# A change to a kernel

A Trainium2 kernel in raw Bass. Each change is traced through the code before it is run; then its result is given, and at the end why.

## The inputs

From the reference program:

~~~python
kernel_name = 'mk_metaformer_d4_conv_nchw128_r4_93643e'
~~~

The reference program's inputs, by name, type and shape:

~~~text
x: float32 [8, 32, 16, 16]
L0_conv_Wq: float32 [32, 32]
L0_conv_bq: float32 [32]
L0_conv_Wk: float32 [32, 32]
L0_conv_bk: float32 [32]
L0_conv_Wv: float32 [32, 32]
L0_conv_bv: float32 [32]
L0_ffn_router_w: float32 [32, 8]
L0_ffn_router_b: float32 [8]
L0_ffn_expert_w: float32 [8, 32, 32]
L0_ffn_expert_b: float32 [8, 32]
L1_conv_W: float32 [32, 32, 3, 3]
L1_ffn_gate_w: float32 [16, 32]
L1_ffn_gate_b: float32 [16]
L1_ffn_weight1: float32 [16, 33, 128]
L1_ffn_weight2: float32 [16, 129, 32]
L2_conv_Wv: float32 [32, 32]
L2_conv_bv: float32 [32]
L2_conv_Wom: float32 [32, 108]
L2_conv_bom: float32 [108]
L2_conv_Wo: float32 [32, 32]
L2_conv_gamma: float32 [32]
L2_conv_beta: float32 [32]
L2_conv_Wc: float32 [32, 32]
L2_ffn_router_w: float32 [32, 8]
L2_ffn_router_b: float32 [8]
L2_ffn_expert_w: float32 [8, 32, 32]
L2_ffn_expert_b: float32 [8, 32]
L3_conv_Wk: float32 [32, 32]
L3_conv_bk: float32 [32]
L3_conv_Wq: float32 [32, 32]
L3_conv_bq: float32 [32]
L3_conv_Wv: float32 [32, 32]
L3_conv_bv: float32 [32]
L3_conv_Wu: float32 [32, 32]
L3_conv_bu: float32 [32]
L3_conv_pos_enc: float32 [4, 3969]
L3_ffn_gate_w: float32 [16, 32]
L3_ffn_gate_b: float32 [16]
L3_ffn_weight1: float32 [16, 33, 128]
L3_ffn_weight2: float32 [16, 129, 32]
~~~

## The kernel

This version passes the check below. Parts that the changes do not touch are left out, as marked.

~~~python
import concourse.bass as bass
from concourse import mybir
from contextlib import ExitStack
B, C, HH, WW = 8, 32, 16, 16
NPIX = HH * WW
P = 128
B4 = P // C
NBH = B // B4
NT = B * NPIX // P
F = NT * C
E8 = 8
E16, HID = 16, 128
HEADS, HC = 4, 8
G, CG, K9 = 4, 8, 9
NA, NR = 2, 9
GP = G // 2
PADW = HH + 2
KG = K9 * G
COLS = 2 * CG * NR
HYN = KG * NR
TRIO = 3 * GP * COLS
PRN = 3 * TRIO
# ... lines 23 to 31 left out
NORM_BANKS = (7, 3, 1, 5, 5, 5, 1, 5)
FILL_BN = 6
FILL_TAIL = 22
FILL_KEYS = (3, 3)
FILL_GATES = 11
# ... lines 37 to 50 stand in the diff
        out[name] = at
        at += n
    return out, at
# ... lines 54 to 66 stand in the diff
           ("gamma", 1), ("beta", 1), ("wc", 128),
           ("r1", 32), ("rb1", E8), ("ew1", B4 * 256), ("eb1", 512)]
WC, NWC = columns(WC_SPEC)
WD_SPEC = [("q1", 128), ("k1", 128), ("v1", 128), ("bq1", 1), ("bk1", 1), ("bv1", 32), ("u1", 128),
           ("bu1", 32), ("rel", 2 * HEADS * NPIX),
           ("gw1", 256), ("gb1", 1), ("w11", E16 * HID), ("w21", E16 * C), ("b21", E16)]
WD, NWD = columns(WD_SPEC)
def metaformer(nc, x_in, cst_in, wa_in, wb_in, wc_in, wd_in, out):
    fp32 = mybir.dt.float32
    ALU, ACT, AX = mybir.AluOpType, mybir.ActivationFunctionType, mybir.AxisListType
    with ExitStack() as ctx:
        widths = {}
        def sb(name, cols, parts=P):
            t = ctx.enter_context(nc.sbuf_tensor(name, [parts, cols], fp32))
            widths[name] = cols
            return t
        def view(t, col, dims, p0=0, n=P):
            if isinstance(t, tuple):
                t, first = t
                col = first + col
            if isinstance(t, Bank):
                t, col = psum, t.at + col
            w = t.shape[1]
            return bass.AP(t, p0 * w + col, [[w, n]] + [list(d) for d in dims])
        sem = lambda name: ctx.enter_context(nc.semaphore(name))
# ... lines 92 to 98 stand in the diff
        mx, nm, rs, den, e0 = (sb(n, 64) for n in ("mx", "nm", "rs", "den", "e0"))
        bqh = sb("bqh", HEADS)
        spare = sb("spare", 32)
# ... lines 102 to 110 stand in the diff
        ACC, D2 = sb("ACC", F), sb("D2", F)
        w2s, wsd = sb("w2s", 1), sb("wsd", 1)
        PB, MK, GX = sb("PB", NPIX), sb("MK", NPIX), sb("GX", NPIX)
        top8 = sb("top8", 8)
        GT = sb("GT", NPIX)
        HB, HT, PA = (QC, 0), (QC, F), (QC, 2 * F)
        OC = sb("OC", P, C)
        OB = sb("OB", B * C)
        c1, c2 = sb("c1", 4), sb("c2", 4)
# ... lines 120 to 126 stand in the diff
        HY = sb("HY", 2 * 2 * HYN)
        PRD = sb("PRD", 2 * PRN)
        SMT = sb("SMT", F)
# ... lines 130 to 135 stand in the diff
                self.at = 512 * i
            def __getitem__(self, key):
                rows, cols = key
                first = cols.start or 0
                return psum[rows, self.at + first:self.at + (512 if cols.stop is None else cols.stop)]
        bank = [Bank(i) for i in range(8)]
# ... lines 142 to 145 left out
        def cv(name, n, c=0, p0=0, np_=P):
            return cst[p0:p0 + np_, CST[name] + c:CST[name] + c + n]
        ident = cv("ident", 128)
        head_s = sem("head_loaded")
        x_in_s, cst_s, wa_s, wb_s, wc_s, wd_s, out_s = (
            sem(n) for n in ("x_loaded", "cst_loaded", "wa_loaded", "wb_loaded", "wc_loaded", "wd_loaded", "stored"))
        dve_chain, pool_set, km_clear = sem("dve_chain"), sem("pool_set"), sem("km_clear")
        x_turned, x_ready = sem("x_turned"), sem("x_ready")
        var_ready, sd_ready, xn_ready, xn_turned, xnc_ready = (
            sem(n) for n in ("var_ready", "sd_ready", "xn_ready", "xn_turned", "xnc_ready"))
        q_done, k_done, v_done, qc_ready, keys_ready, vt_ready, bqh_ready = (
            sem(n) for n in ("q_done", "k_done", "v_done", "qc_ready", "keys_ready", "vt_ready", "bqh_ready"))
        act_keys_ready = sem("act_keys_ready")
        scored, nm_ready, p_ready, pt_done, pts_ready, av_done = (
            sem(n) for n in ("scored", "nm_ready", "p_ready", "pt_done", "pts_ready", "av_done"))
        yg_ready, yg_turned = sem("yg_ready"), sem("yg_turned")
        kc_ready, vm_ready, scored3, nm3_ready, p3_ready, pt3_done, pts3_dve, pts3_act = (
            sem(n) for n in ("kc_ready", "vm_ready", "scored3", "nm3_ready", "p3_ready", "pt3_done", "pts3_dve", "pts3_act"))
        av3_done, yv_ready, yv_turned = (sem(n) for n in ("av3_done", "yv_ready", "yv_turned"))
        pad_asked, pad_ready = sem("pad_asked"), sem("pad_ready")
        att_ready, att_turned, attc_ready, u_done = (
            sem(n) for n in ("att_ready", "att_turned", "attc_ready", "u_done"))
        routed, gate_ready, ex_ready, expert_done, expert_used = (
            sem(n) for n in ("routed", "gate_ready", "ex_ready", "expert_done", "expert_used"))
        halved = sem("halved")
# ... lines 171 to 178 stand in the diff
        ec_logits, ec_max, ec_exp, g_ready, g_turned, gt_ready, pooled, pa_ready = (
            sem(n) for n in ("ec_logits", "ec_max", "ec_exp", "g_ready", "g_turned", "gt_ready", "pooled", "pa_ready"))
        h_done, h_ready, o_done, oc_ready, oc_turned, ob_ready, ec_out = (
            sem(n) for n in ("h_done", "h_ready", "o_done", "oc_ready", "oc_turned", "ob_ready", "ec_out"))
        om_done, om_used, val_done, val_used, lxa_ready, xw_ready, lxa_clear = (
            sem(n) for n in ("om_done", "om_used", "val_done", "val_used", "lxa_ready", "xw_ready", "lxa_clear"))
        def pointed(turn, b):
            return 3 * turn + (1 if b == 0 else 2 if b < B4 else 3)
        t_done, lxt_ready, sel_done, abs_done, hat_ready, dy_ready, hy_abs, hy_ready, hym_ready, prod_done, prod_used = (
            sem(n) for n in ("t_done", "lxt_ready", "sel_done", "abs_done", "hat_ready", "dy_ready", "hy_abs", "hy_ready",
                             "hym_ready", "prod_done", "prod_used"))
        paired = sem("paired")
        smp_ready, smp_turned, sc_ready, mean_done, mean_ready, sum_ready, sum_done, cen_ready, sq_ready, sq_done, bn_ready, dc_ready = (
            sem(n) for n in ("smp_ready", "smp_turned", "sc_ready", "mean_done", "mean_ready", "sum_ready", "sum_done", "cen_ready",
                             "sq_ready", "sq_done", "bn_ready", "dc_ready"))
# ... lines 194 to 199 stand in the diff
        @block.sync
        def _(sp):
            for bh in range(NBH):
                sp.dma_start(XC[:, bh * NPIX:(bh + 1) * NPIX],
# ... lines 204 to 211 stand in the diff
                sp.dma_start(out[bh * B4:(bh + 1) * B4].rearrange("b c y x -> (b c) (y x)"),
                             XC[:, bh * NPIX:(bh + 1) * NPIX]).then_inc(out_s, 16)
            sp.wait_ge(out_s, 16 * NBH)
        @block.gpsimd
        def _(pool):
            def ones_row(turn):
                pool.memset(view(PA, 0, [[1, F]], n=C), 0.0).then_inc(pa_set, 1)
# ... lines 219 to 227 stand in the diff
            by_trio = lambda t, col: view(t, col, [[NR, 3], [3 * NR, 3 * G], [1, NR]])
            by_point = lambda t, n: view(t, n * KG, [[3 * G, 3], [1, 3 * G], [0, NR]])
            def rows_off(turn, b):
                i = B * turn + b
                pool.wait_ge(lxa_ready, pointed(turn, b))
# ... lines 233 to 243 left out
            def pairs(turn, b, half):
                i = B * turn + b
                pool.wait_ge(prod_used, IMQ * i + 3 + half)
                first, second = (view(prd(i, half), t * TRIO, [[1, TRIO]]) for t in range(2))
                pool.tensor_tensor(second, second, first, ALU.add).then_inc(paired, 1)
            def last(turn, b, half):
                i = B * turn + b
                pool.wait_ge(prod_used, IMQ * i + 5 + half)
                pool.wait_ge(paired, 4 * i + 1 + half)
                second, third = (view(prd(i, half), t * TRIO, [[1, TRIO // GP]]) for t in (1, 2))
                pool.tensor_tensor(second, second, third, ALU.add).then_inc(paired, 1)
            def top2(turn):
                for s in range(NT // 2):
                    pool.wait_ge(expert_used, turn * 8 + s + 1)
                    first, last = (view(PR, (s % 3) * 512 + o, [[256, 2], [E8, C], [1, E8 // 2]]) for o in (0, E8 // 2))
                    pool.tensor_tensor(first, first, last, ALU.add).then_inc(halved, 1)
                    if s == 4:
                        pool.wait_ge(bias_ready, turn + 1)
# ... lines 262 to 291 stand in the diff
                for b in range(B):
                    if b + 1 < B:
                        rows_off(turn, b + 1)
                    pairs(turn, b, 0)
                    if b + 1 < B:
# ... lines 297 to 301 left out
            pool.memset(view(VM, 0, [[1, HEADS * F]]), 0.0).then_inc(km_clear, 1)
            top2(1)
            pool.wait_ge(scored3, 4 * GROUPS3)
            ones_row(1)
        @block.scalar
        def _(act):
            tables = [0]
# ... lines 309 to 331 stand in the diff
                act.wait_ge(km_clear, clear)
                act.wait_ge(k_done, clear)
                for bh in range(NBH):
                    for b4 in range(B4 - ACT_KEYS[clear - 1], B4):
                        act.activation(view(KM, (bh * B4 + b4) * NPIX, [[1, NPIX]], C * b4, C),
                                       view(bank[0], bh * NPIX, [[1, NPIX]], C * b4, C), ACT.Identity,
                                       bias=view(w, bias, [[1, 1]], C * b4, C)).then_inc(act_keys_ready, 1)
            def attend(first, steps):
                for s in range(first, first + steps + 4):
                    if s < first + steps:
                        act.wait_ge(nm_ready, s + 1)
                        for j in range(2):
                            u = 2 * (s - first) + j
                            at = (s % 3) * 512 + j * 256
                            ins = act.activation(SM[:, at:at + 256], SM[:, at:at + 256], ACT.Exp, scale=-1.0,
                                                 bias=nm[:, u:u + 1], accum_out=rs[:, u:u + 1])
                        ins.then_inc(p_ready, 1)
                    if s - 4 >= first and s % 4 == 3:
                        gr = s // 4 - 1
                        act.wait_ge(av_done, gr + 1)
                        act.activation(view(YG, (gr - first // 4) * NPIX, [[1, NPIX]]), bank[1 + 2 * (gr % 2)][:, 0:NPIX],
                                       ACT.Copy).then_inc(yg_ready, 1)
            def top2(turn):
# ... lines 355 to 359 left out
                act.activation(SQ[:, :], bank[7][:, :], ACT.Copy).then_inc(bias_ready, 1)
            def expert_choice(turn):
                act.wait_ge(ec_max, turn + 1)
                act.activation(PB[:, :], MK[:, :], ACT.Exp, bias=nm[:, 0:1], accum_out=rs[:, 0:1]).then_inc(ec_exp, 1)
                table(ACT.Gelu)
                act.wait_ge(g_turned, turn + 1)
                act.activation(GT[:, :], bank[2][:, 0:NPIX], ACT.Copy).then_inc(gt_ready, 1)
                act.wait_ge(pooled, turn + 1)
                act.wait_ge(pa_set, 2 * turn + 1)
                act.activation(view(PA, 0, [[1, B], [C, E16]], n=C), view(bank[3], 0, [[E16, B], [1, E16]], n=C),
                               ACT.Copy).then_inc(pa_ready, 1)
                act.wait_ge(h_done, turn + 1)
                act.activation(view(HB, 0, [[1, F]]), bank[4][:, :], ACT.Gelu).then_inc(h_ready, 1)
                act.wait_ge(h_turned, turn + 1)
                act.activation(view(HT, 0, [[1, F]]), bank[6][:, :], ACT.Copy).then_inc(ht_ready, 1)
            act.dma_start(cst[:, 0:HEAD], cst_in[:, 0:HEAD]).then_inc(head_s, 16)
# ... lines 376 to 380 left out
            act.activation(QC[:, 0:F], bank[1][:, :], ACT.Identity, bias=wa[:, WA["bq0"]:WA["bq0"] + 1]).then_inc(qc_ready, 1)
            keys(wa, WA["bk0"], 1)
            attend(0, 8)
            act.wait_ge(pad_asked, 1)
# ... lines 385 to 408 stand in the diff
            norm(3, "eps5", then=ACT.Exp)
            expert_choice(0)
            norm(4, "eps6")
            def points_out(i):
                act.wait_ge(t_done, i + 1)
                after(act, sel_done, 9 * (i - 1))
                act.activation(view(LXT, i % 2 * NPIX, [[1, NPIX]], n=LXW), bank[7][0:LXW, 0:NPIX],
                               ACT.Copy).then_inc(lxt_ready, 1)
            def rows_hat(i):
                hy = view(HY, i % 2 * 2 * HYN, [[1, 2 * HYN]])
                act.wait_ge(dy_ready, i + 1)
                act.activation(hy, hy, ACT.Abs).then_inc(hy_abs, 1)
                act.wait_ge(hy_abs, i + 1)
                act.activation(hy, hy, ACT.Relu, scale=-1.0, bias=cv("one", 1)).then_inc(hy_ready, 1)
            def hats(i, t):
# ... lines 424 to 426 left out
                for quad in range(3):
                    act.wait_ge(sel_done, 9 * i + 3 * t + quad + 1)
                    act.activation(view(HX, hx + quad * NPIX, [[1, NPIX]]), bank[4 + quad][:, 0:NPIX], ACT.Abs,
                                   bias=cv("mx", 1)).then_inc(abs_done, 1)
                act.wait_ge(abs_done, 9 * i + 3 * t + 3)
                act.activation(view(HX, hx, [[1, 3 * NPIX]]), view(HX, hx, [[1, 3 * NPIX]]), ACT.Relu, scale=-1.0,
                               bias=cv("one", 1)).then_inc(hat_ready, 1)
            def deform(turn, src, src_ready, count):
# ... lines 435 to 461 left out
                if turn == 0:
                    act.activation(YC[:, :], ACC[:, :], ACT.Relu, scale=c1[:, 2:3],
                                   bias=wc[:, WC["beta"]:WC["beta"] + 1]).then_inc(dc_ready, 1)
# ... lines 465 to 472 left out
            def heads(h):
                act.activation(QC[:, h * F:(h + 1) * F], bank[7][:, :], ACT.Identity, scale=cv("hm", 1, h),
                               bias=bqh[:, h:h + 1]).then_inc(qc_ready, 1)
            def probabilities(s):
                act.wait_ge(nm3_ready, s + 1)
                for j in range(2):
                    u, at = 2 * s + j, s % 6 * 512 + j * 256
                    ins = act.activation(view(SM3, at, [[1, 256]]), view(SM3, at, [[1, 256]]), ACT.Exp, scale=-1.0,
                                         bias=nm[:, u:u + 1], accum_out=rs[:, u:u + 1])
# ... lines 482 to 503 left out
        def _(dve):
            links = [0]
            def link(ins):
                links[0] += 1
                ins.then_inc(dve_chain, 1)
                dve.wait_ge(dve_chain, links[0])
# ... lines 510 to 513 left out
            def norm(n):
                half = NT // 2
                of = lambda t, bh: view(t, bh * NPIX, [[C, half], [1, C]])
                per_tile = lambda t, bh: view(t, bh * half, [[1, half], [0, C]])
                one = lambda t, bh: t[:, bh * half:(bh + 1) * half]
                steps = (lambda bh: dve.tensor_reduce(one(s16, bh), of(XT, bh), AX.X, ALU.add),
                         lambda bh: dve.tensor_scalar(one(mean, bh), one(s16, bh), 1.0 / C, None, ALU.mult),
                         lambda bh: dve.tensor_tensor(of(XN, bh), of(XT, bh), per_tile(mean, bh), ALU.subtract),
                         lambda bh: dve.tensor_tensor(of(SQ, bh), of(XN, bh), of(XN, bh), ALU.mult),
                         lambda bh: dve.tensor_reduce(one(var, bh), of(SQ, bh), AX.X, ALU.add))
                for k, step in enumerate(steps):
                    for bh in range(NBH):
                        if k:
                            dve.wait_ge(dve_chain, links[0] - 1)
                        ins = step(bh)
                        if k < len(steps) - 1:
                            links[0] += 1
                            ins.then_inc(dve_chain, 1)
                        else:
                            ins.then_inc(var_ready, 1)
                            if bh == 0:
                                dve.wait_ge(dve_chain, links[0])
                for bh in range(NBH):
                    dve.wait_ge(sd_ready, NBH * n + bh + 1)
                    link(dve.reciprocal(one(rstd, bh), one(sd, bh)))
                    dve.tensor_tensor(of(XN, bh), of(XN, bh), per_tile(rstd, bh), ALU.mult).then_inc(xn_ready, 1)
                dve.wait_ge(xn_ready, NBH * (n + 1))
# ... lines 541 to 571 left out
            def top2(turn, rb, w):
                by_e = lambda t: view(t, 0, [[E8, NT], [1, E8]])
                one = lambda t: view(t, 0, [[1, NT], [0, E8]])
# ... lines 575 to 614 left out
                link(dve.tensor_scalar(MK[:, :], bank[1][:, 0:NPIX], w[:, at["gb"]:at["gb"] + 1], None, ALU.add))
# ... lines 616 to 658 left out
            dve.wait_ge(wb_s, 16)
            link(dve.tensor_tensor(view(RINGS, 0, [[1, 288]]), wb[:, WB["wf"]:WB["wf"] + 288],
                                   wb[:, WB["wf"]:WB["wf"] + 288], ALU.mult))
            link(dve.tensor_reduce(w2s[:, :], view(RINGS, 0, [[1, 288]]), AX.X, ALU.add))
            link(dve.tensor_tensor(view(RINGS, 0, [[C, 9], [1, C]]), view(wb, WB["wf"], [[C, 9], [1, C]]),
                                   view(cst, CST["dtaps"], [[1, 9], [0, C]]), ALU.mult))
# ... lines 665 to 697 stand in the diff
            norm(4)
            dve.wait_ge(wc_s, 16)
            link(dve.tensor_tensor(view(base, 0, [[3 * KG, 2], [1, 3 * KG]]), view(cst, CST["geo"], [[3 * KG, 2], [1, 3 * KG]]),
                                   view(wc, WC["bom"], [[0, 2], [1, 3 * KG]]), ALU.add))
            def offsets(turn, n):
                half = n % 2
                bk, col, b, count = ((bank[4 + half], 0, 0, 1), (bank[half], 3 * KG, 1, B4 - 1), (bank[half], 0, B4, B4))[n // 2]
                dve.wait_ge(om_done, 6 * turn + n + 1)
                dve.tensor_tensor(view(OM, (2 * b + half) * KG, [[2 * B * KG, 3], [2 * KG, count], [1, KG]]),
                                  view(bk, col, [[KG, 3], [3 * KG, count], [1, KG]]),
                                  view(base, half * 3 * KG, [[KG, 3], [0, count], [1, KG]]), ALU.add).then_inc(om_used, 1)
                dve.wait_ge(om_used, 6 * turn + n + 1)
            def points(b, count):
# ... lines 711 to 718 left out
                dve.scalar_tensor_tensor(lxa[1], twelves(AM), BIG, twelves(LX), ALU.mult, ALU.add).then_inc(lxa_ready, 1)
            def values(turn, bh):
                dve.wait_ge(val_done, NBH * turn + bh + 1)
                dve.tensor_tensor(view(VB, bh * B4 * COLS, [[NR, VALS], [1, NR]]), view(bank[2], 0, [[1, VALS], [VALS, NR]]),
                                  view(wc, WC["bval"], [[1, VALS], [0, NR]]), ALU.add).then_inc(val_used, 1)
# ... lines 724 to 732 left out
            def sums(i, half, part):
                bh, b4 = divmod(i % B, B4)
                at = bh * NPIX + half * P + b4 * C
                if part == 2:
                    dve.wait_ge(paired, 4 * i + 3 + half)
                    ins = dve.tensor_reduce(view(SMT, at, [[1, C // 2]]),
                                            view(prd(i, half), TRIO, [[3 * NR, C // 2], [1, 3 * NR]]), AX.X, ALU.add)
                    if half:
                        ins.then_inc(smp_ready, 1)
                    return
                c = C // 2 + part * (C // 4)
                dve.wait_ge(prod_used, IMQ * i + 5 + half)
                dve.wait_ge(paired, 4 * i + 1 + half)
                dve.tensor_reduce(view(SMT, at + c, [[1, C // 4]]),
                                  view(prd(i, half), TRIO + c * 3 * NR, [[3 * NR, C // 4], [TRIO, 2], [1, 3 * NR]]), AX.XY,
                                  ALU.add)
# ... lines 749 to 814 left out
            def weights(s):
# ... lines 816 to 845 left out
        def _(pe):
            def turn4(dst, src, s):
                for g in range(4):
                    ins = pe.transpose(dst[:, g * P:(g + 1) * P], src[:, g * P:(g + 1) * P], ident)
                ins.then_inc(s, 1)
            def keep_warm(bk, count):
                for _ in range(count):
                    pe.matmul(bk[:, 0:P], ident, ident, start=True, stop=True)
            def norm(n):
                keep_warm(bank[NORM_BANKS[n]], FILL[n])
                for bh in range(NBH):
                    pe.wait_ge(xn_ready, NBH * n + bh + 1)
                    for half in range(2):
                        g = 2 * bh + half
                        ins = pe.transpose(bank[NORM_BANKS[n] if bh else 0][:, half * P:(half + 1) * P],
                                           XN[:, g * P:(g + 1) * P], ident)
                    ins.then_inc(xn_turned, 1)
            def w_(t, at, n=P, p0=0, np_=P):
                return t[p0:p0 + np_, at:at + n]
# ... lines 865 to 922 left out
            def top2(turn, w, at, nx):
# ... lines 924 to 928 left out
                for s in range(NT // 2):
                    after(pe, expert_used, 8 * turn + s - 3)
                    bk = bank[2 + s % 4]
# ... lines 932 to 944 left out
            def expert_choice(turn, w, at, nx):
# ... lines 946 to 965 left out
                for e in range(E16):
                    q, j = divmod(e, 4)
                    ins = pe.matmul(bank[4][C * j:C * (j + 1), q * HID:(q + 1) * HID], view(PA, e * C, [[1, C]], n=C + 1),
                                    w[0:C + 1, at["w1"] + e * HID:at["w1"] + (e + 1) * HID], start=True, stop=True,
                                    skip_group_check=True)
# ... lines 971 to 981 left out
                pe.transpose(bank[6][:, 0:C], OC[:, :], cst[0:C, CST["ident"]:CST["ident"] + C]).then_inc(oc_turned, 1)
# ... lines 983 to 996 left out
            pe.wait_ge(yg_ready, 2)
            for g in range(4):
                ins = pe.transpose(bank[0][:, g * P:(g + 1) * P], view(YG, g * P, [[1, P]]), ident)
            ins.then_inc(yg_turned, 1)
# ... lines 1001 to 1039 stand in the diff
            pe.wait_ge(wc_s, 16)
            def turn_points(turn, b):
                i = B * turn + b
                pe.wait_ge(lxa_ready, pointed(turn, b))
                after(pe, lxt_ready, i)
# ... lines 1045 to 1215 left out
def _constants(np):
    c = np.zeros((P, NCST), np.float32)
    def put(name, a):
        c[:, CST[name]:CST[name] + a.shape[1]] = a
# ... lines 1220 to 1222 left out
    ky, kx = pix // WW, pix % WW
    for half in range(2):
# ... lines 1225 to 1238 left out
    put("hm", (p[:, None] % C // HC == np.arange(HEADS)) * np.float32(HC ** -0.5))
    put("mx", -(p[:, None] % WW))
    row, col = p[:, None] % 32, np.arange(3 * P)[None]
    put("select", (row // 8 == col // P) & (row % 8 == col % P // WW) & (p[:, None] < LXW))
    put("yg", np.tile(np.arange(NR), (P, 1)))
# ... lines 1244 to 1256 stand in the diff
    def blocks(w):
        r = np.zeros((P, B4 * w.shape[1]), f)
        for b in range(B4):
            r[b * C:(b + 1) * C, b * w.shape[1]:(b + 1) * w.shape[1]] = w
        return r
    def rows(v):
        return np.tile(v.reshape(1, -1), (P, 1))
    def pack(spec, n, parts):
        out = np.zeros((P, n), f)
        for name, width in spec.items():
            v = parts[name]
            out[0:v.shape[0], width:width + v.shape[1]] = v
        return out
# ... lines 1270 to 1276 left out
    def ec(i):
        l = f"L{i}_ffn_"
        gw = np.zeros((P, NBH, B, E16), f)
        for b in range(B):
            gw[b % B4 * C:(b % B4 + 1) * C, b // B4, b] = a[l + "gate_w"].T
        gb = np.tile(a[l + "gate_b"], B).reshape(P, 1)
        w1 = a[l + "weight1"].transpose(1, 0, 2).reshape(C + 1, E16 * HID)
        w2 = a[l + "weight2"][:, :HID].transpose(1, 0, 2).reshape(HID, E16 * C)
        b2 = a[l + "weight2"][:, HID].T
        return gw.reshape(P, NBH * P), gb, w1, w2, b2
    col4 = lambda v: np.tile(v, B4).reshape(P, 1)
    wa = pack(WA, NWA, {"q0": blocks(a["L0_conv_Wq"].T), "k0": blocks(a["L0_conv_Wk"].T),
# ... lines 1289 to 1303 stand in the diff
    for g in range(G):
        bval[g, :, :, :, g % 2] = a["L2_conv_bv"].reshape(G, CG)[g]
        for b in range(B4):
            val[b, :, g, b, :, g % 2] = a["L2_conv_Wv"].reshape(C, G, CG)[:, g]
    wo = a["L2_conv_Wo"].reshape(GP, 2, CG, C).transpose(0, 2, 1, 3).reshape(C, C)
    r1, rb1, ew1, eb1 = top2(2)
    wc = pack(WC, NWC, {"om": blocks(a["L2_conv_Wom"][:, kinds]), "bom": rows(a["L2_conv_bom"][kinds]),
# ... lines 1311 to 1317 left out
    for half in range(2):
        q = half * P + p
        at = (pix[None] // WW - q[:, None] // WW + HH - 1) * span + pix[None] % WW - q[:, None] % WW + WW - 1
        rel[:, half] = a["L3_conv_pos_enc"][:, at].transpose(1, 0, 2)
    gw, gb, w1, w2, b2 = ec(3)
    wd = pack(WD, NWD, {"q1": blocks(a["L3_conv_Wq"].T), "k1": blocks(a["L3_conv_Wk"].T),
# ... lines 1324 to 1341 left out
~~~

## The check

Each version is built for the chip and then run in the instruction-level simulator with its race detector on. The run must end, and the outputs must be finite and agree with the reference within bounds. A version can fail by a data race, a semaphore race, a deadlock, NaN or inf, wrong values, a read of memory that it has not written, or a refusal by the build. The simulator fills memory that was never written with NaN and refuses most reads of bytes that still belong to an earlier tile.

## Change 1, to the kernel above

~~~diff
--- before.py
+++ after.py
@@ -37,14 +37,32 @@
 FILL, FILL_EC = (18, 23, 40, 20, 12, 22, 40, 22), 16
 GROUPS3 = 8
 ON_ACT = 2
-SHARED = 7
-D_TAPS, A_TAPS = (0, 2, 4, 6, 8), (1, 3, 5)
-TAPS = (0, 1, 2, SHARED, 4, 3, 6, 5, 8)
-UNITS = [(tap, j) for tap in TAPS for j in range(4)]
-ON_DVE = [tap in D_TAPS or (tap == SHARED and j < 2) for tap, j in UNITS]
-DVE_UNITS = sum(ON_DVE)
-ACT_UNITS = len(UNITS) - DVE_UNITS
-DRING, ARING = DVE_UNITS // 2, ACT_UNITS // 2
+ROWS = B * (HH + 1) - 1
+XRN = (ROWS + 2) * PADW
+SLOT = B * (HH + 1) * WW
+ON_ACT1 = (4, 4, 4, 4, 4, 4, 3, 3)
+IN_PAIRS = (2, 2, 2, 1, 1, 1, 1, 1)
+ONE, TWO, ABS = 4, 12, 7
+LINEAR_AT, SQUARE_AT, NORM_AT, D2_AT = 3, 11, 36, 22
+def distance_jobs():
+    act, one, two = [], [], []
+    for g in range(8):
+        taps = [(tap + g) % 9 for tap in range(9)]
+        on_act, on_dve = taps[:ON_ACT1[g]], taps[ON_ACT1[g]:]
+        act += [(g, (tap,)) for tap in on_act]
+        paired = 2 * IN_PAIRS[g]
+        two += [(g, tuple(on_dve[k:k + 2])) for k in range(0, paired, 2)]
+        one += [(g, (tap,)) for tap in on_dve[paired:]]
+    n, m = len(one) + len(two), len(two)
+    dve = [(two if 0 < k < n - 1 and k * m // (n - 2) > (k - 1) * m // (n - 2) else one).pop(0) for k in range(n)]
+    ends = []
+    for jobs, on_dve in ((dve, True), (act, False)):
+        t = 0
+        for k, (g, taps) in enumerate(jobs):
+            t += (TWO if len(taps) == 2 else ONE) if on_dve else ABS
+            ends.append((t, on_dve, k, g))
+    return dve, act, [job[1:] for job in sorted(ends)]
+DVE_JOBS, ACT_JOBS, PE_JOBS = distance_jobs()
 def columns(spec):
     at, out = 0, {}
     for name, n in spec:
@@ -54,13 +72,13 @@
 HEAD = 128 + 4
 CST_SPEC = [("ident", 128), ("one", 1), ("eps6", 1), ("eps5", 1), ("zero", 1),
             ("mask", 512), ("floor", 2), ("npad", 2), ("hm", HEADS), ("geo", 2 * 3 * KG), ("select", 3 * P), ("mx", 1), ("yg", NR),
-            ("rep1", 60), ("rep2", 60), ("nrep", 128), ("nhalf", 128), ("avg", 128),
+            ("rep1", 60), ("rep2", 60), ("nhalf", C), ("dsel", 3 * C), ("avg", 128),
             ("ecmask", B), ("keys", E8), ("dtaps", 9)]
 CST, NCST = columns(CST_SPEC)
 WA_SPEC = [("q0", 128), ("k0", 128), ("v0", 128), ("bq0", 1), ("bk0", 1), ("bv0", 32)]
 WA, NWA = columns(WA_SPEC)
 WB_SPEC = [("r0", 32), ("rb0", E8), ("ew0", B4 * 256), ("eb0", 512),
-           ("lw", 288), ("wf", 288), ("w9", 9 * 128),
+           ("lw", 72), ("wf", 288), ("w3", 3 * C),
            ("gw0", 256), ("gb0", 1), ("w10", E16 * HID), ("w20", E16 * C), ("b20", E16)]
 WB, NWB = columns(WB_SPEC)
 WC_SPEC = [("om", B4 * 3 * KG), ("bom", 3 * KG), ("val", G * VALS), ("bval", VALS), ("wo", 128),
@@ -92,7 +110,7 @@
         XT, XN, XNC, YC = sb("XT", F), sb("XN", F), sb("XNC", F), sb("YC", F)
         SQ = sb("SQ", F)
         XC = sb("XC", F)
-        cst, wa, wb, wc, wd = sb("cst", NCST), sb("wa", NWA), sb("wb", NWB), sb("wc", NWC), sb("wd", NWD)
+        cst, wa, wb, wc, wd = sb("cst", NCST), sb("wa", NWA), sb("wb", max(NWB, 2 * PRN)), sb("wc", NWC), sb("wd", NWD)
         s16, mean, var, sd, rstd = (sb(n, NT) for n in ("s16", "mean", "var", "sd", "rstd"))
         QC, VT = sb("QC", HEADS * F), sb("VT", F)
         SM = sb("SM", 3 * 512)
@@ -102,9 +120,7 @@
         LG, EX, KEY, S1, S2, GW = (sb(n, NT * E8) for n in ("LG", "EX", "KEY", "S1", "S2", "GW"))
         PR = sb("PR", 3 * 512)
         Y2 = sb("Y2", F)
-        XP, SQP = sb("XP", NBH * PADW * PADW), sb("SQP", NBH * PADW * PADW)
-        BX = sb("BX", NBH * PADW * WW)
-        RINGS = sb("RINGS", (DRING + ARING) * F)
+        RINGS = sb("RINGS", 18 * F)
         PTS, YG = (RINGS, 0), (RINGS, TURNED * 512)
         KM = (RINGS, TURNED * 512 + 10 * NPIX)
         SM3, VM = (RINGS, TURNED * 512), (RINGS, TURNED * 512 + 6 * 512)
@@ -120,7 +136,7 @@
         base = sb("base", 2 * 3 * KG)
         OM = sb("OM", 3 * B * 2 * KG)
         LX, LY, MM = ((OM, t * B * 2 * KG) for t in range(3))
-        AM = (BX, 0)
+        AM = sb("AM", B * 2 * KG)
         LXA = sb("LXA", B * 2 * LXW)
         VB = sb("VB", B * COLS)
         HX, LXT, XW = (RINGS, 0), (RINGS, 2 * HXN), (RINGS, 2 * HXN + 2 * NPIX)
@@ -130,6 +146,9 @@
         def prd(i, half):
             return (wb if i % 2 else PRD, half * PRN)
         KC, YV = (PRD, 0), (PRD, F)
+        XR, XS = (PRD, 0), (PRD, XRN)
+        DVE_RING = ((RINGS, 0), (RINGS, SLOT), (wd, 0))
+        ACT_RING = ((RINGS, 2 * SLOT), (RINGS, 3 * SLOT), (wd, SLOT))
         psum = ctx.enter_context(nc.psum_tensor("bank", [P, 8 * 512], fp32))
         class Bank:
             def __init__(self, i):
@@ -171,8 +190,8 @@
         pa_set, h_turned, ht_ready = sem("pa_set"), sem("h_turned"), sem("ht_ready")
         gw_ready, gw_turned, gwt_ready, bias_done, bias_ready, xt_biased = (
             sem(n) for n in ("gw_ready", "gw_turned", "gwt_ready", "bias_done", "bias_ready", "xt_biased"))
-        xp_ready, dsum_ready, box_ready, pool_chain, l2_done, d2_ready, l2_ready, lo_ready, lo_turned = (
-            sem(n) for n in ("xp_ready", "dsum_ready", "box_ready", "pool_chain", "l2_done", "d2_ready", "l2_ready",
+        xr_act, xr_dve, xs_loaded, linear_done, squared, l2_done, d2_ready, l2_ready, lo_ready, lo_turned = (
+            sem(n) for n in ("xr_act", "xr_dve", "xs_loaded", "linear_done", "squared", "l2_done", "d2_ready", "l2_ready",
                              "lo_ready", "lo_turned"))
         d_ready, d_used, a_ready, a_used = (
             sem(n) for n in ("d_ready", "d_used", "a_ready", "a_used"))
@@ -194,6 +213,14 @@
         bnv_ready, bsd_ready, yc_ready, wc_done = (sem(n) for n in ("bnv_ready", "bsd_ready", "yc_ready", "wc_done"))
         fin_turned, fin_ready = sem("fin_turned"), sem("fin_ready")
         block = ctx.enter_context(nc.Block())
+        def turned(n, bh):
+            return NBH * n + (NBH if n > 2 else 0) + bh + 1
+        images = lambda m, step, count: [[step * (HH + 1) * PADW, count], [PADW, HH], [1, WW]]
+        def xr_at(m, tap):
+            return (m * (HH + 1) + tap // 3) * PADW + tap % 3
+        def spread_out(eng_copy, bh, pair):
+            return eng_copy(view(XR, xr_at(4 * pair + bh, 4), images(0, 2, 2)),
+                            view(bank[(0, 1, 3, 4)[2 * bh + pair]], 0, [[NPIX, 2], [WW, HH], [1, WW]]))
         def after(eng, s, value):
             if not isinstance(value, int) or value > 0:
                 eng.wait_ge(s, value)
@@ -204,8 +231,14 @@
                              x_in[bh * B4:(bh + 1) * B4].rearrange("b c y x -> (b c) (y x)")).then_inc(x_in_s, 16)
             sp.dma_start(cst[:, HEAD:], cst_in[:, HEAD:]).then_inc(cst_s, 16)
             sp.dma_start(wa[:, :], wa_in).then_inc(wa_s, 16)
-            sp.dma_start(wb[:, :], wb_in).then_inc(wb_s, 16)
+            sp.dma_start(wb[:, 0:NWB], wb_in).then_inc(wb_s, 16)
             sp.dma_start(wc[:, :], wc_in).then_inc(wc_s, 16)
+            sp.wait_ge(xr_act, NBH)
+            sp.wait_ge(xr_dve, NBH)
+            for kx in range(3):
+                sp.dma_start(view(XS, 0, [[1, XRN - kx]], C * kx, C),
+                             view(XR, kx, [[1, XRN - kx]], C * kx, C)).then_inc(xs_loaded, 16)
+            sp.wait_ge(lo_ready, NBH)
             sp.dma_start(wd[:, :], wd_in).then_inc(wd_s, 16)
             for bh in range(NBH):
                 sp.wait_ge(fin_ready, bh + 1)
@@ -219,9 +252,7 @@
                 pool.wait_ge(pa_set, 2 * turn + 1)
                 pool.memset(view(PA, 0, [[1, F]], C, 1), 1.0).then_inc(pa_set, 1)
             pool.memset(view(KM, 0, [[1, B * NPIX]]), 0.0).then_inc(km_clear, 1)
-            pool.memset(XP[:, :], 0.0).then_inc(pool_set, 1)
-            pool.memset(SQP[:, :], 0.0).then_inc(pool_set, 1)
-            pool.wait_ge(pool_set, 2)
+            pool.memset(view(XR, 0, [[1, XRN]]), 0.0).then_inc(pool_set, 1)
             ones_row(0)
             pool.wait_ge(pa_set, 2)
             pool.memset(LXA[:, :], 0.0).then_inc(lxa_clear, 1)
@@ -262,30 +293,7 @@
                         pool.tensor_tensor(XT[:, :], XT[:, :], SQ[:, :], ALU.add).then_inc(xt_biased, 1)
             pool.wait_ge(pa_set, 2)
             top2(0)
-            links = [0]
-            def add(out, a, b, op=ALU.add):
-                links[0] += 1
-                pool.tensor_tensor(out, a, b, op).then_inc(pool_chain, 1)
-                pool.wait_ge(pool_chain, links[0])
-            def tap_of(tap):
-                return view(XP, tap // 3 * PADW + tap % 3, [[PADW * PADW, NBH], [PADW, HH], [1, WW]])
             pool.wait_ge(cst_s, 16)
-            pool.wait_ge(xp_ready, 1)
-            total = view(SQ, 0, [[NPIX, NBH], [WW, HH], [1, WW]])
-            add(total, tap_of(D_TAPS[0]), tap_of(D_TAPS[1]))
-            for tap in D_TAPS[2:-1]:
-                add(total, total, tap_of(tap))
-            pool.tensor_tensor(total, total, tap_of(D_TAPS[-1]), ALU.add).then_inc(dsum_ready, 1)
-            inner = lambda t: view(t, PADW + 1, [[PADW * PADW, NBH], [PADW, HH], [1, WW]])
-            add(inner(SQP), inner(XP), inner(XP), ALU.mult)
-            rows = lambda d: view(SQP, d, [[PADW * PADW, NBH], [PADW, PADW], [1, WW]])
-            across = view(BX, 0, [[PADW * WW, NBH], [WW, PADW], [1, WW]])
-            add(across, rows(0), rows(1))
-            add(across, across, rows(2))
-            down = lambda d: view(BX, d * WW, [[PADW * WW, NBH], [WW, HH], [1, WW]])
-            box = view(YC, 0, [[NPIX, NBH], [WW, HH], [1, WW]])
-            add(box, down(0), down(1))
-            pool.tensor_tensor(box, box, down(2), ALU.add).then_inc(box_ready, 1)
             for turn in range(2):
                 rows_off(turn, 0)
                 masked(turn, 0)
@@ -309,23 +317,19 @@
             def table(func):
                 act.activation(spare[:, tables[0]:tables[0] + 1], cv("one", 1), func)
                 tables[0] += 1
-            def norm(n, eps, padded=False, then=None):
+            def deviations(n, eps):
                 table(ACT.Sqrt)
                 for bh in range(NBH):
                     act.wait_ge(var_ready, NBH * n + bh + 1)
                     act.activation(sd[:, 8 * bh:8 * bh + 8], var[:, 8 * bh:8 * bh + 8], ACT.Sqrt, scale=1.0 / C,
                                    bias=cv(eps, 1)).then_inc(sd_ready, 1)
-                if padded:
-                    act.wait_ge(pool_set, 2)
+            def norm(n, eps, then=None):
+                deviations(n, eps)
                 for bh in range(NBH):
-                    act.wait_ge(xn_turned, NBH * n + bh + 1)
-                    src = bank[NORM_BANKS[n] if bh else 0]
-                    if padded:
-                        ins = act.activation(view(XP, bh * PADW * PADW + PADW + 1, [[PADW, HH], [1, WW]]),
-                                             view(src, 0, [[WW, HH], [1, WW]]), ACT.Copy)
-                    else:
-                        ins = act.activation(XNC[:, bh * NPIX:(bh + 1) * NPIX], src[:, 0:NPIX], ACT.Copy)
-                ins.then_inc(xp_ready if padded else xnc_ready, 1)
+                    act.wait_ge(xn_turned, turned(n, bh))
+                    ins = act.activation(XNC[:, bh * NPIX:(bh + 1) * NPIX],
+                                         bank[NORM_BANKS[n] if bh else 0][:, 0:NPIX], ACT.Copy)
+                ins.then_inc(xnc_ready, 1)
                 if then is not None:
                     table(then)
             def keys(w, bias, clear):
@@ -385,24 +389,29 @@
             act.activation(e0[:, 0:NT], den[:, 0:NT], ACT.Exp).then_inc(pad_ready, 1)
             norm(1, "eps5", then=ACT.Exp)
             top2(0)
-            norm(2, "eps6", padded=True)
+            deviations(2, "eps6")
             act.wait_ge(wb_s, 16)
-            act.wait_ge(xp_ready, 1)
-            def distances(i):
-                k = 0
-                for n, (tap, j) in enumerate(UNITS):
-                    if ON_DVE[n]:
-                        continue
-                    after(act, a_used, ACT_UNITS * i + k + 1 - ARING)
-                    slot = (DRING + k % ARING) * F
-                    w_at = WB["lw"] + i * len(UNITS) + 4 * tap + j
-                    act.activation(view(RINGS, slot, [[NPIX, NBH], [WW, HH], [1, WW]]),
-                                   view(XP, tap // 3 * PADW + tap % 3, [[PADW * PADW, NBH], [PADW, HH], [1, WW]]),
-                                   ACT.Abs, scale=-1.0, bias=view(wb, w_at, [[1, 1]])).then_inc(a_ready, 1)
-                    k += 1
-            distances(0)
-            with act.Fori(1, 8) as i:
-                distances(i)
+            act.wait_ge(pool_set, 1)
+            def distance(k, first, step, count):
+                g, (tap,) = ACT_JOBS[k]
+                return act.activation(view(ACT_RING[k % len(ACT_RING)], first * (HH + 1) * WW,
+                                           [[step * (HH + 1) * WW, count], [WW, HH], [1, WW]]),
+                                      view(XR, xr_at(first, tap), images(0, step, count)), ACT.Abs, scale=-1.0,
+                                      bias=view(wb, WB["lw"] + 9 * g + tap, [[1, 1]]))
+            for bh in range(NBH):
+                act.wait_ge(xn_turned, NBH * 2 + 2 * bh + 1)
+                spread_out(lambda o, i: act.activation(o, i, ACT.Copy), bh, 0).then_inc(xr_act, 1)
+                act.wait_ge(xr_act, bh + 1)
+                act.wait_ge(xr_dve, bh + 1)
+                ins = distance(0, bh, 2, B4)
+            ins.then_inc(a_ready, 1)
+            for k in range(1, len(ACT_JOBS)):
+                after(act, a_used, k + 1 - len(ACT_RING))
+                distance(k, 0, 1, B).then_inc(a_ready, 1)
+                if k == SQUARE_AT:
+                    act.wait_ge(linear_done, 1)
+                    act.activation(view(XS, 0, [[1, XRN - 2]], n=3 * C), view(XS, 0, [[1, XRN - 2]], n=3 * C),
+                                   ACT.Square).then_inc(squared, 1)
             table(ACT.Sqrt)
             act.wait_ge(d2_ready, 1)
             act.activation(D2[:, :], D2[:, :], ACT.Sqrt).then_inc(l2_ready, 1)
@@ -665,33 +674,48 @@
             link(dve.tensor_reduce(wsd[:, :], view(RINGS, 0, [[1, 288]]), AX.X, ALU.add))
             top2(0, WB["rb0"], wb)
             norm(2)
-            dve.wait_ge(xp_ready, 1)
-            def maxima(i):
-                k = 0
-                for n, (tap, j) in enumerate(UNITS):
-                    if not ON_DVE[n]:
-                        continue
-                    after(dve, d_used, DVE_UNITS * i + k + 1 - DRING)
-                    w_at = WB["lw"] + i * len(UNITS) + 4 * tap + j
-                    dve.tensor_scalar(view(RINGS, (k % DRING) * F, [[NPIX, NBH], [WW, HH], [1, WW]]),
-                                      view(XP, tap // 3 * PADW + tap % 3, [[PADW * PADW, NBH], [PADW, HH], [1, WW]]),
-                                      view(wb, w_at, [[1, 1]]), None, ALU.max).then_inc(d_ready, 1)
-                    k += 1
-            maxima(0)
-            with dve.Fori(1, 8) as i:
-                maxima(i)
-            dve.wait_ge(l2_done, 1)
-            link(dve.tensor_scalar(D2[:, :], bank[5][:, :], -2.0, w2s[:, 0:1], ALU.mult, ALU.add))
-            dve.tensor_scalar(D2[:, :], D2[:, :], 1e-12, None, ALU.max).then_inc(d2_ready, 1)
+            dve.wait_ge(pool_set, 1)
+            def larger(k, first, step, count):
+                g, (tap,) = DVE_JOBS[k]
+                return dve.tensor_scalar(view(DVE_RING[k % len(DVE_RING)], first * (HH + 1) * WW,
+                                              [[step * (HH + 1) * WW, count], [WW, HH], [1, WW]]),
+                                         view(XR, xr_at(first, tap), images(0, step, count)),
+                                         view(wb, WB["lw"] + 9 * g + tap, [[1, 1]]), None, ALU.max)
+            def two_larger(k):
+                g, taps = DVE_JOBS[k]
+                out = view(DVE_RING[k % len(DVE_RING)], 0, [[WW, ROWS], [1, WW]])
+                x = [view(XR, xr_at(0, tap), [[PADW, ROWS], [1, WW]]) for tap in taps]
+                w = [view(wb, WB["lw"] + 9 * g + tap, [[1, 1]]) for tap in taps]
+                link(dve.tensor_scalar(out, x[0], w[0], None, ALU.max))
+                return dve.scalar_tensor_tensor(out, x[1], w[1], out, ALU.max, ALU.add)
+            for bh in range(NBH):
+                dve.wait_ge(xn_turned, NBH * 2 + 2 * bh + 2)
+                spread_out(dve.tensor_copy, bh, 1).then_inc(xr_dve, 1)
+                dve.wait_ge(xr_dve, bh + 1)
+                dve.wait_ge(xr_act, bh + 1)
+                ins = larger(0, bh, 2, B4)
+            ins.then_inc(d_ready, 1)
+            for k in range(1, len(DVE_JOBS)):
+                after(dve, d_used, k + 1 - len(DVE_RING))
+                if len(DVE_JOBS[k][1]) == 2:
+                    two_larger(k).then_inc(d_ready, 1)
+                else:
+                    larger(k, 0, 1, B).then_inc(d_ready, 1)
+                if k == D2_AT:
+                    dve.wait_ge(l2_done, 1)
+                    link(dve.tensor_scalar(D2[:, :], bank[5][:, :], -2.0, w2s[:, 0:1], ALU.mult, ALU.add))
+                    dve.tensor_scalar(D2[:, :], D2[:, :], 1e-12, None, ALU.max).then_inc(d2_ready, 1)
             dve.wait_ge(l2_ready, 1)
-            dve.wait_ge(d_used, 8 * DVE_UNITS)
-            dve.wait_ge(a_used, 8 * ACT_UNITS)
-            link(dve.scalar_tensor_tensor(ACC[:, :], bank[2][:, :], wsd[:, 0:1], D2[:, :], ALU.subtract, ALU.subtract))
-            dve.scalar_tensor_tensor(ACC[:, :], ACC[:, :], -1.0, D2[:, :], ALU.mult, ALU.subtract).then_inc(lo_ready, 1)
-            dve.wait_ge(lo_turned, 1)
-            for g in range(4):
-                ins = dve.tensor_tensor(view(XT, g * P, [[C, B4], [1, C]]), view(XT, g * P, [[C, B4], [1, C]]),
-                                        view(bank[0], g * P, [[1, B4], [B4, C]]), ALU.add)
+            dve.wait_ge(d_used, len(DVE_JOBS))
+            dve.wait_ge(a_used, len(ACT_JOBS))
+            for bh in range(NBH):
+                half = lambda t: t[:, bh * NPIX:(bh + 1) * NPIX]
+                link(dve.scalar_tensor_tensor(half(ACC), half(bank[2]), wsd[:, 0:1], half(D2), ALU.subtract, ALU.subtract))
+                dve.scalar_tensor_tensor(half(ACC), half(ACC), -1.0, half(D2), ALU.mult, ALU.subtract).then_inc(lo_ready, 1)
+            for bh in range(NBH):
+                dve.wait_ge(lo_turned, bh + 1)
+                ins = dve.tensor_tensor(XT[:, bh * NPIX:(bh + 1) * NPIX], XT[:, bh * NPIX:(bh + 1) * NPIX],
+                                        bank[(0, 6)[bh]][:, 0:NPIX], ALU.add)
             link(ins)
             norm(3)
             expert_choice(0, wb, {"gb": WB["gb0"], "b2": WB["b20"]})
@@ -1001,39 +1025,55 @@
             norm(1)
             pe.wait_ge(wb_s, 16)
             top2(0, wb, {"r": WB["r0"], "eb": WB["eb0"], "ew": WB["ew0"]}, 2)
-            norm(2)
-            pe.wait_ge(xp_ready, 1)
-            def tap_of(t, tap):
-                return view(t, tap // 3 * PADW + tap % 3, [[PADW * PADW, NBH], [PADW, HH], [1, WW]])
-            def sums(i):
-                kd = ka = 0
-                for n, (tap, j) in enumerate(UNITS):
-                    if ON_DVE[n]:
-                        pe.wait_ge(d_ready, DVE_UNITS * i + kd + 1)
-                        slot, rep, used = (kd % DRING) * F, "rep2", d_used
-                        kd += 1
-                    else:
-                        pe.wait_ge(a_ready, ACT_UNITS * i + ka + 1)
-                        slot, rep, used = (DRING + ka % ARING) * F, "rep1", a_used
-                        ka += 1
-                    pe.matmul(bank[2][32 * j:32 * j + 32, :], cv(rep, 32, 28 - 4 * i), RINGS[:, slot:slot + F],
-                              start=(i == 0 and tap == TAPS[0]), stop=(i == 7 and tap == TAPS[-1]),
-                              skip_group_check=True).then_inc(used, 1)
-            def dot(tap):
-                pe.matmul(bank[5][:, :], w_(wb, WB["w9"] + tap * P), tap_of(XP, tap), start=(tap == 0), stop=False)
-            for i, dots in enumerate(((0,), (1, 2), (3,), (4,), (5, 6), (7,), (8,), ())):
-                sums(i)
-                for tap in dots:
-                    dot(tap)
-                if i == 6:
-                    pe.wait_ge(box_ready, 1)
-                    pe.matmul(bank[5][:, :], cv("nhalf", P), YC[:, :], start=False, stop=True).then_inc(l2_done, 1)
-                    pe.wait_ge(dsum_ready, 1)
-                    pe.matmul(bank[2][:, :], cv("nrep", P), SQ[:, :], start=False, stop=False, skip_group_check=True)
-                    pe.matmul(bank[2][0:64, :], cv("nrep", 64), tap_of(XP, SHARED), start=False, stop=False,
-                              skip_group_check=True)
-            pe.wait_ge(lo_ready, 1)
-            turn4(bank[0], ACC, lo_turned)
+            keep_warm(bank[NORM_BANKS[2]], FILL[2])
+            for bh in range(NBH):
+                pe.wait_ge(xn_ready, NBH * 2 + bh + 1)
+                for pair in range(2):
+                    for j in range(2):
+                        for half in range(2):
+                            t = 8 * bh + 4 * half + 2 * pair + j
+                            for copy in range(4):
+                                ins = pe.matmul(view(bank[(0, 1, 3, 4)[2 * bh + pair]], j * NPIX + half * P, [[1, P]],
+                                                     C * copy, C), XN[:, t * C:(t + 1) * C], ident, start=True, stop=True,
+                                                skip_group_check=True)
+                    ins.then_inc(xn_turned, 1)
+            pairs_of = lambda t, at, j: view(t, at + 2 * j * (HH + 1) * WW, [[(HH + 1) * WW, 2], [1, NPIX]])
+            def sum_over(weights, ky, j, bk, **flags):
+                return pe.matmul(bk[32 * j:32 * j + 32, :], weights,
+                                 view(XS, xr_at(2 * j, 3 * ky), images(0, 1, 2), n=3 * C), skip_group_check=True, **flags)
+            for n, (on_dve, k, g) in enumerate(PE_JOBS):
+                if on_dve:
+                    pe.wait_ge(d_ready, k + 1)
+                    slot, rep, used = DVE_RING[k % len(DVE_RING)], "rep2", d_used
+                else:
+                    pe.wait_ge(a_ready, k + 1)
+                    slot, rep, used = ACT_RING[k % len(ACT_RING)], "rep1", a_used
+                for j in range(B4):
+                    ins = pe.matmul(bank[2][32 * j:32 * j + 32, :], cv(rep, 32, 28 - 4 * g), pairs_of(slot, 0, j),
+                                    start=(n == 0), stop=(n == len(PE_JOBS) - 1), skip_group_check=True)
+                ins.then_inc(used, 1)
+                if n == LINEAR_AT:
+                    pe.wait_ge(xs_loaded, 16 * 3)
+                    for ky in range(3):
+                        for j in range(B4):
+                            sum_over(wb[0:3 * C, WB["w3"] + C * ky:WB["w3"] + C * (ky + 1)], ky, j, bank[5],
+                                     start=(ky == 0), stop=False)
+                    for ky in range(3):
+                        for j in range(B4):
+                            ins = sum_over(cv("dsel", C, C * ky, np_=3 * C), ky, j, bank[2], start=False, stop=False)
+                    ins.then_inc(linear_done, 1)
+                if n == NORM_AT:
+                    pe.wait_ge(squared, 1)
+                    for ky in range(3):
+                        for j in range(B4):
+                            ins = sum_over(cv("nhalf", C, np_=3 * C), ky, j, bank[5], start=False, stop=(ky == 2))
+                    ins.then_inc(l2_done, 1)
+            for bh in range(NBH):
+                pe.wait_ge(lo_ready, bh + 1)
+                for half in range(2):
+                    g = 2 * bh + half
+                    ins = pe.transpose(bank[(0, 6)[bh]][:, half * P:(half + 1) * P], ACC[:, g * P:(g + 1) * P], ident)
+                ins.then_inc(lo_turned, 1)
             norm(3)
             expert_choice(0, wb, {"gw": WB["gw0"], "w1": WB["w10"], "w2": WB["w20"]}, 3)
             norm(4)
@@ -1244,13 +1284,16 @@
     rep = p[:, None] // C == np.arange(60) - 28
     put("rep1", rep)
     put("rep2", 2.0 * rep)
-    put("nrep", -1.0 * (p[:, None] // C == p[None] % B4))
-    put("nhalf", -0.5 * (p[:, None] // C == p[None] % B4))
+    put("nhalf", np.full((P, C), -0.5))
+    on_dve = np.zeros((8, 9))
+    for g, taps in DVE_JOBS:
+        on_dve[g, list(taps)] = 1
+    ky, kx, f = np.arange(3)[None, :, None], np.minimum(p // C, 2)[:, None, None], np.arange(C)[None, None]
+    put("dsel", -on_dve[f // 4, 3 * ky + kx].reshape(P, 3 * C))
     put("avg", (p[:, None] % C == p[None] % C) / (B * NPIX))
     put("ecmask", p[:, None] // E16 == np.arange(B))
     put("keys", np.tile(E8 - np.arange(E8), (P, 1)))
-    dt = np.array([[ON_DVE[UNITS.index((t, j))] for t in range(9)] for j in range(4)])
-    put("dtaps", dt[p // 32])
+    put("dtaps", on_dve[p % C // 4])
     return c
 def _layouts(np, a):
     f = np.float32
@@ -1289,15 +1332,12 @@
                         "v0": blocks(a["L0_conv_Wv"].T), "bq0": col4(a["L0_conv_bq"]), "bk0": col4(a["L0_conv_bk"]),
                         "bv0": rows(a["L0_conv_bv"])})
     w = a["L1_conv_W"].reshape(C, C, 9)
-    lw = w.reshape(4, 8, C, 9).transpose(2, 1, 3, 0).reshape(C, 288)
-    wf = np.repeat(w.transpose(0, 2, 1).reshape(C, 288), B4, axis=0)
-    w9 = np.zeros((B4, C, 9, C, B4), f)
-    for b in range(B4):
-        w9[b, :, :, :, b] = w.transpose(1, 2, 0)
+    lw = w.reshape(8, 4, C, 9).transpose(1, 2, 0, 3).reshape(P, 72)
+    wf = np.tile(w.transpose(0, 2, 1).reshape(C, 288), (B4, 1))
+    w3 = w.reshape(C, C, 3, 3).transpose(3, 1, 2, 0).reshape(3 * C, 3 * C)
     r0, rb0, ew0, eb0 = top2(0)
     gw, gb, w1, w2, b2 = ec(1)
-    wb = pack(WB, NWB, {"r0": r0, "rb0": rb0, "ew0": ew0, "eb0": eb0, "lw": np.tile(lw, (B4, 1)), "wf": wf,
-                        "w9": w9.reshape(P, 9 * P), "gw0": gw, "gb0": gb, "w10": w1, "w20": w2, "b20": b2})
+    wb = pack(WB, NWB, {"r0": r0, "rb0": rb0, "ew0": ew0, "eb0": eb0, "lw": lw, "wf": wf, "w3": w3, "gw0": gw, "gb0": gb, "w10": w1, "w20": w2, "b20": b2})
     kinds = np.array([[g * 3 * K9 + (2 * k + t if t < 2 else 2 * K9 + k) for k in range(K9) for g in range(G)]
                       for t in range(3)]).reshape(-1)
     val, bval = np.zeros((B4, C, G, B4, CG, 2), f), np.zeros((G, 32, B4, CG, 2), f)
~~~

### Trace

1. Hunks in order.
- Constants: `ROWS`=135, `XRN`=137·18=2466, `SLOT`=2176, job lists.
- Specs: `nrep` removed; `nhalf` 32, `dsel` 96, `lw` 72, `w3` 96.
- `wb` width `max(NWB, 2 * PRN)`.
- `XP`, `SQP`, `BX` removed; `RINGS` 18·F.
- `AM` gets its own tensor.
- `XR`, `XS` in `PRD`; rings in `RINGS` and `wd`.
- Four semaphores out, five in.
- Helpers `turned`, `xr_at`, `spread_out` (banks 0, 1, 3, 4).
- Sync: three `XR`→`XS` DMAs; `wd` load delayed.
- Pool: one memset of `XR`; sum block removed.
- ACT: `norm` split; new distance loop, Square on `XS`.
- DVE: new max loop; tail split by `bh`, banks 0 and 6.
- PE: spreading matmuls, job loop on banks 2 and 5, split transposes.
- Host constants and layouts.

2. Do the views fit? `PRN`=2592, so `PRD` has 5184 columns; `XS` ends at 4932. Four slots take 8704 of 9216. Two slots in `wd` take 4352; `rel`, `w11` and `w21` alone give 4608. `NWB`=4865, so `wb` is 5184 wide (6137 before), enough for `prd`. `AM`=576 equals old `BX`. SBUF use shrinks.

3. Job counts. Pairs: 6+3+2=11; singles: 3+9+8=20; n=31. `k*11//29` steps at k=3, 6, 8, 11, 14, 16, 19, 22, 24, 27, 29: eleven pops, both lists empty exactly. Job 0 is single (g 0, tap 8), so `g, (tap,)` unpacks. ACT has 30 jobs, PE 61. Taps: 42+30=72.

4. `xn_turned`. Norms 0 and 1 give 1..4; the new PE block gives 5..8. ACT waits 5 and 7 and reads banks 0 and 3; DVE waits 6 and 8 and reads banks 1 and 4. `turned(3, bh)`=9, 10 follows on. The Trainium skill, "PSUM — Partial Sum Buffer", states that matmuls complete in program order, so the increment on the last covers its group. While a bank is read, PE writes only a later bank. Were banks 3 and 4 free? Their `top2` readers are in lines left out; DVE's `top2(0, …)` precedes `norm(2)`, whose `xn_ready` PE awaits.

5. Layout. `t = 8*bh + 4*half + b4` with b4=2·pair+j; the product with `ident` gives [32 channels, 128 pixels] on each of four quadrants, filling the bank. `spread_out` places it at image m=4·pair+bh+2j=2·b4+bh. `pairs_of(slot, 0, j)` reads m=2j, 2j+1, so output quadrant j is b4 and columns are (bh, pixel). Transposing `ACC` block g=2·bh+half yields (b4, f) columns, the order of `XT`.

6. Who writes `XR` first? The memset raises `pool_set` to 1, and both ACT and DVE carry `wait_ge(pool_set, 1)` before copying. The other printed names in `PRD`, `KC`, `YV` and `prd`, are not used in printed lines before this layer.

7. Does job 0 for bh=0 collide with the other engine's copy for bh=1? Image m's interior is rows 17m+1..17m+16, columns 1..16. Tap 0 (ACT) reads rows 17m..17m+15; tap 8 (DVE) reads rows 17m+2..17m+17, columns 2..17. Rows 17m and 17m+17 are padding. Even-image reads therefore share no byte with odd-image writes, though the ranges interleave. Each engine waits `xr_act` and `xr_dve` ≥ bh+1, its own write included. Job 0's two instructions write different images and only the second increments; the PSUM page calls these queues strict FIFO, which is the only support for the first having finished, and it was issued before the bh=1 copy that the engine itself awaits.

8. Bounds. `two_larger`, tap 8: last read 136·18+17=2465 < 2466; it writes 2160 columns, and `link` orders the in-place read. Its gap rows are finite and PE skips them. Both tensor inputs start at partition 0. `XS` for kx=2 holds columns 0..2463. The Square covers 2464 columns on 96 partitions; `sum_over` reads at most 136·18+15=2463. Every byte read is written.

9. `XS` ordering. SP waits `xr_act`, `xr_dve` ≥ 2; PE waits the full `16 * 3`. The Square waits `linear_done`, raised by the last linear matmul; the `nhalf` matmuls wait `squared`. The DMA pattern takes partitions from dim 0 only, with rows of under 10 KiB.

10. Ring reuse. Job k waits `used` ≥ k−2: k=3 waits 1 (slot 0), k=30 waits 28 (job 27, slot 0). PE increments after all four j. Third slots live in `wd`; its load follows `sp.wait_ge(lo_ready, NBH)`, which follows DVE's `d_used` ≥ 31 and `a_used` ≥ 30. The `wd_s` waits are in lines left out.

11. Is there a cycle? PE order starts D0(4), A0(7), D1(8), D2(12); n=3 needs only the DMAs. ACT after k=11 waits `linear_done` from n=3. DVE after k=22 waits `l2_done` from n=36. D18 ends at 76+48=124 with 17 ACT jobs before it, so it is n=35; n=36 is A17 (126). PE thus needs D≤18, A≤17 and `squared`, all available before DVE blocks.

12. Accumulation bits. Bank 2: `start=(n == 0)` once per quadrant; bank 5: `start=(ky == 0)` once per quadrant. The PSUM page states that a start clears only the quadrants written, so the four groups are independent. DVE reads bank 5 after `l2_done` while PE writes bank 2. The next printed write to bank 5, `keep_warm` of `norm(3)`, follows `lo_ready`. The 96-row, 32-column stationary operand starts at partition 0 with 512 moving columns; the Trainium skill does not say more on that shape.

13. Values. `lw` partition (f%4, c), column 9g+tap; `cv(rep, 32, 28 - 4*g)` sends partition group q to output 4g+q. |x−w|=2·max−x−w: `rep2` gives the first term, `dsel` indexed `[f // 4, 3*ky+kx]` the second, `dtaps` `on_dve[p % C // 4]` with tiled `wf` the third. `w3` is (kx, c)×(ky, f), matching `XS` shifted by kx.

14. Tail. `lo_ready` 1, 2 gate the `ACC` halves; DVE reads bank 2, then bank 0 after `lo_turned` 1 while PE writes bank 6, then bank 6 after 2. No bank is shared.

15. Removed pool block. It carried waits on `xp_ready`, `pool_chain`, and earlier `pool_set` 2. Pool's next step, `rows_off`, opens with `wait_ge(lxa_ready, …)`, which DVE raises after `norm(4)`. `masked` is left out. `YC` is rewritten whole in `deform`; `SQ` in `norm`.

16. Weighing. No printed line yields a fault. The riskiest new access is the reuse of `wd` as ring slots before its load, closed by `sp.wait_ge(lo_ready, NBH)`; next are the interleaved `XR` accesses of step 7, disjoint by row. Residual risk lies in a race report there or a refusal of a new operand shape. The forecast is a pass.

Verdict before the run: it passes the check (chance of passing: 82 in 100).

### Result

The version passed the check. It also gave the right result on a Trainium2 chip.

## Why change 1 passed

A near version failed with a data race:

~~~text
PsumBankConflict: PSUM bank conflict (core 0): DVE READ(bank) and the earlier PE WRITE(bank) both use PSUM bank 3, partitions 0-31, and nothing orders them: the earlier instruction is PE instruction #174 and engine DVE is only synchronized with PE instructions through #159.
Prior Instruction I-3125 :  PE Matmult out=[dt.float32@bank_set+1536:[[4096, 128], [1, 128]]] in=[dt.float32@cst_set:[[1663, 128], [1, 128]], dt.float32@cst_set:[[1663, 128], [1, 128]]] start_tensor_calc=True stop_tensor_calc=True tile_size=(128, 128) tile_position=(0, 0) 
[cut]
~~~

From that version to this one:

~~~diff
--- before.py
+++ after.py
@@ -1026,5 +1026,5 @@
             pe.wait_ge(wb_s, 16)
             top2(0, wb, {"r": WB["r0"], "eb": WB["eb0"], "ew": WB["ew0"]}, 2)
-            keep_warm(bank[3], FILL[2])
+            keep_warm(bank[NORM_BANKS[2]], FILL[2])
             for bh in range(NBH):
                 pe.wait_ge(xn_ready, NBH * 2 + bh + 1)
~~~

The weakest place is the filler `keep_warm(bank[NORM_BANKS[2]], FILL[2])`, which the change writes out where `norm(2)` stood on PE. No wait stands directly before these matmuls, so they can start while DVE is still inside `top2`. There the experts rotate through `bank[2 + s % 4]` for s = 0..7, that is banks 2 to 5, and `bank[7]` holds the bias that ACT copies into `SQ`. `NORM_BANKS[2]` is 1, outside both; this line keeps it right, as it did inside `norm(2)` before the change.

The near version aims the filler at `bank[3]`. The message shows it: I-3125 writes offset 1536 = 3·512, 128 columns, both inputs from `cst`, the shape of `keep_warm`. DVE then reads bank 3 synchronized only through PE #159, while the write is #174. The read is likely an expert read in `top2`; the message is cut and those lines are left out.

The rule stands in the message, and the harm in the Trainium skill, "PSUM — Partial Sum Buffer": two engines on one bank and quadrant that nothing orders can collide, and colliding readers mostly get wrong data. The spreading matmuls also write banks 3 and 4, but behind `pe.wait_ge(xn_ready, NBH * 2 + bh + 1)`. The near version on a chip: not run.

The trace in hindsight. The forecast was right. The reasons missed the access that the near version breaks: no step checks the bank of `keep_warm(bank[NORM_BANKS[2]], FILL[2])`. Step 4 freed banks 3 and 4 through `xn_ready`, correct for the spreading matmuls, but the filler precedes that wait. Steps 6 to 10, 12 and 14 closed some of the other new accesses.

Steps 4, 10 and 15 rested on left-out lines (`top2` readers, `wd_s` waits, `masked`). Step 7 leaned on queue order for job 0's first instruction. The pass settles the doubts of step 16: no race report on the interleaved `XR` accesses, no refusal of the 96-row operand. The values were also right on a chip.

To carry over. When a change writes out or moves filler matmuls such as `keep_warm` that stand before the engine's next semaphore wait, list the PSUM banks that other engines may still read from the previous stage and check that the filler's bank is not among them.
